# A change to a kernel

A Trainium2 kernel in raw Bass. Each change is traced through the code before it is run; then its result is given, and at the end why.

## The inputs

From the reference program:

~~~python
kernel_name = 'mk_xattn_ffn_d1_seqx_r8_0a059a'
~~~

The reference program's inputs, by name, type and shape:

~~~text
x: float32 [4, 256, 256]
ctx_1024: float32 [4, 256, 128]
L0_xattn_in_proj_w: float32 [256, 128]
L0_xattn_conv_w: float32 [256, 4]
L0_xattn_conv_b: float32 [256]
L0_xattn_x_proj_w: float32 [40, 256]
L0_xattn_dt_proj_w: float32 [256, 8]
L0_xattn_dt_proj_b: float32 [256]
L0_xattn_A_log: float32 [256, 16]
L0_xattn_D: float32 [256]
L0_ffn_Wg: float32 [256, 8]
L0_ffn_w1: float32 [8, 256, 1024]
L0_ffn_w2: float32 [8, 1024, 256]
~~~

## The kernel

This version passes the check below. Parts that the changes do not touch are left out, as marked.

~~~python
from contextlib import ExitStack
import numpy as np
import concourse.bass as bass
from concourse import mybir
F32 = mybir.dt.float32
F32R = mybir.dt.float32r
BF16 = mybir.dt.bfloat16
U32 = mybir.dt.uint32
ALU = mybir.AluOpType
ACT = mybir.ActivationFunctionType
AX = mybir.AxisListType
P = 128
B, L, DM = 4, 256, 256
DC = 128
DI, DS, TAPS, DR = 256, 16, 4, 8
EC = DI // P
T = B * L
TILES = T // P
BT = L // P
NE, TOPK, DFF = 8, 2, 1024
CAP = (5 * T * TOPK // NE + 3) // 4
SLOTS = NE * CAP
ET = (CAP + P - 1) // P
EROWS = [min(P, CAP - t * P) for t in range(ET)]
FC = DFF // P
KC = DM // P
ROW = DM + 2
# ... lines 28 to 31 left out
NCH = DTB + 1
CID, CTRI, CDST = 0, P, 2 * P
CIOTA = CDST + TILES
CBASE = CIOTA + NE
CEND = CBASE + BT * NE
NCONST = CEND + BT * NE
BC = 2 * DS
XPC = 2 * BC
WP = 4
FP = FC // WP
PAIRS = DS // 2
STEPS = B * PAIRS
DRING = 4
CASTS = 2
HRING = 3
SUMS = 2
SLOTS_DA = 2
W1_LATER = 4
EXP_SET = "natural_log_exp_and_others"
YBANK, CBANK, BBANK, WBANK, DABANK = 0, 1, 2, 3, 4
V0BANK = DABANK + 2
# ... lines 53 to 58 stand in the diff
    return slice(b * L, (b + 1) * L)
def tiles_range(b):
    return range(b * BT, (b + 1) * BT)
def tiles_of(b):
    return slice(b * BT, (b + 1) * BT)
def build(nc, x, ctx_t, inproj_t, xproj_t, dt_small, conv_w, chan, wg, w1, w2, consts, slot_numbers, sel,
          out):
    xe_dram = nc.dram_tensor("expert_rows", [SLOTS, ROW], F32, kind="Internal").ap()
    b_dram = nc.dram_tensor("b_rows", [B, DS, L], F32, kind="Internal").ap()
    with ExitStack() as ctx:
        def alloc(stack, name, shape, dt=F32):
            return stack.enter_context(nc.sbuf_tensor(name, shape, dt))
        def sb(name, shape, dt=F32):
            return alloc(ctx, name, shape, dt)
        cst = sb("cst", [P, NCONST])
        ident = cst[:, CID:CID + P]
        ch = sb("ch", [P, EC, NCH])
        x1 = sb("x1", [P, TILES, DM])
        wgs = sb("wgs", [P, KC, NE])
        w1raw = sb("w1raw", [P, KC, DFF])
        w2raw = sb("w2raw", [P, FC, DM])
        w1hi = sb("w1hi", [P, KC, DFF], F32R)
        w1lo = sb("w1lo", [P, KC, DFF], F32R)
# ... lines 82 to 109 left out
        xe = sb("xe", [P, ET, ROW])
        xrow = sb("xrow", [P, TILES, TOPK, ROW])
        meta0 = sb("meta0", [P, ET, 2])
        numbers = sb("numbers", [P, CAP])
        takes = sb("takes", [P, BT, CAP], F32R)
# ... lines 115 to 135 left out
        xnt = sm("xnt", [P, KC, BT * P])
        bsb = [sm(f"bsb{i}", [P, DS, L]) for i in range(2)]
        dbu = [sm(f"dbu{i}", [P, EC, 2, L]) for i in range(DRING)]
        h = [sm(f"h{i}", [P, EC, 2, L]) for i in range(HRING)]
        hc = [sm(f"hc{i}", [P, EC, 2, L]) for i in range(SUMS)]
        zs = w2raw
        conv0 = xnt
        spe, spl, spd, spt = [w1raw[:, i // 2, (i % 2) * EC * L:(i % 2 + 1) * EC * L].rearrange("p (c t) -> p c t", c=EC)
                              for i in range(4)]
        scan_mem.close()
        w2hi = sb("w2hi", [P, FC, DM], F32R)
        w2lo = sb("w2lo", [P, FC, DM], F32R)
        xthi = sb("xthi", [P, KC, SLOTS], F32R)
        xtlo = sb("xtlo", [P, KC, SLOTS], F32R)
        hthi = sb("hthi", [P, FC, CAP], F32R)
        htlo = sb("htlo", [P, FC, CAP], F32R)
        eot = sb("eot", [P, KC, CAP])
        eo = sb("eo", [P, ET, DM])
        so_far = sb("so_far", [P, ET, DM])
        ps = ctx.enter_context(nc.psum_tensor("ps", [P, 8, 2 * L], F32))
        y = ps[:, YBANK, :].rearrange("p (t e) -> p t e", e=DI)
        def by_chunk(bank):
            return ps[:, bank, :].rearrange("p (c t) -> p c t", c=EC)
# ... lines 159 to 165 stand in the diff
            "z_stats z_var z_rstd z_mean z_scale zs_done zt_psum zt_done wg_psum wg_done "
            "b_psum b_done c_psum da_done half_done scan_done dbu_done first_dbu mult_half mult_done ysum_done "
            "gate_done x1_done ln_var ln_eps ln_rstd ln_neg ln_scale xn_done xt_psum xt_done lg_psum top_bias top_exp "
            "oh_done pos_psum row_done rowhi_done rowlo_done gates_done slots_done scattered0 scattered1 takes_done numbers_in meta_in "
            "w1hi_done w1lo_done w2hi_done w2lo_done xet_psum xthi_done xtlo_done meta_done "
            "h_psum hthi_done htlo_done o_psum o_done r_psum last_psum so_far_set so_far_in0 so_far_in1 so_far_in2 r_done res_out x1_out dve_step").split()}
        block = ctx.enter_context(nc.Block())
        @block.sync
        def _(sp):
            sp.dma_start(ctxs[:, cols(0)], ctx_t[:, cols(0)]).then_inc(s["ctx_in0"], 16)
            sp.dma_start(xps[:], xproj_t).then_inc(s["xps_in"], 16)
            sp.dma_start(xnat[:, tiles_of(0), :], x[:, tiles_of(0), :]).then_inc(s["x_in0"], 16)
            sp.dma_start(brow[0:XPC, 0:BC], sel).then_inc(s["sel_in"], 16)
            sp.dma_start(cst[:], consts).then_inc(s["small_in"], 16)
            sp.dma_start(wgs[:], wg).then_inc(s["small_in"], 16)
            sp.dma_start(ctxs[:, L:T], ctx_t[:, L:T]).then_inc(s["ctx_in"], 16)
            sp.dma_start(xnat[:, BT:TILES, :], x[:, BT:TILES, :]).then_inc(s["x_in"], 16)
            sp.dma_start(numbers[:], slot_numbers).then_inc(s["numbers_in"], 16)
            sp.dma_start(dtb[:], dt_small[0:1, 2 * DI:3 * DI].to_broadcast([P, DI])).then_inc(s["dtb_in"], 16)
            def spread_b(b):
                sp.wait_ge(s["brow_done"], b + 1)
                sp.dma_start(b_dram[b], brow[0:DS, :]).then_inc(s["brow_out"], 16)
                sp.wait_ge(s["brow_out"], 16 * (b + 1))
                if b >= 2:
                    sp.wait_ge(s["dbu_done"], PAIRS * (b - 1) - 1)
                for name, n0, n1 in (("b_lo_in", 0 if b else 2 * CASTS, PAIRS), ("b_hi_in", PAIRS, DS)):
# ... lines 192 to 198 left out
            sp.wait_ge(s["fill_made"], 1)
            sp.dma_start(xe_dram.rearrange("(t p) r -> p t r", p=P),
                         fill[:, None, :].to_broadcast([P, SLOTS // P, ROW])).then_inc(s["xe_filled"], 16)
# ... lines 202 to 207 left out
            sp.dma_start(w1raw[:], w1[0]).then_inc(s["w1_in"], 16)
            x1_to_out(2)
            sp.wait_ge(s["zt_psum"], B)
            sp.dma_start(w2raw[:], w2[0]).then_inc(s["w2_in"], 16)
            def rows_in(e):
                sp.dma_start(xe[:, 0:2, :], xe_dram[e * CAP:e * CAP + 2 * P].rearrange("(t p) r -> p t r", p=P)).then_inc(s["xe_in"], 16)
                sp.dma_start(xe[0:EROWS[2], 2, :], xe_dram[e * CAP + 2 * P:(e + 1) * CAP]).then_inc(s["xe_in"], 16)
# ... lines 215 to 217 left out
            def w1_load(e):
                sp.wait_ge(s["w1hi_done"], WP * e)
                sp.wait_ge(s["w1lo_done"], WP * e)
                sp.dma_start(w1raw[:], w1[e]).then_inc(s["w1_in"], 16)
            w1_load(1)
            for e in range(1, NE):
                if e == 1:
                    sp.wait_ge(s["xet_psum"], KC)
                    sp.wait_ge(s["scattered1"], 16 * BT * TOPK)
                    rows_in(1)
                    sp.dma_start(meta0[:, 0:2, :], xe_dram[0:2 * P, DM:ROW].rearrange("(t p) r -> p t r", p=P)
                                 ).then_inc(s["meta_in"], 16)
                    sp.dma_start(meta0[0:EROWS[2], 2, :], xe_dram[2 * P:CAP, DM:ROW]
                                 ).then_inc(s["meta_in"], 16)
                if e > 1:
                    sp.wait_ge(s["xet_psum"], e - 1 + KC)
                    sp.wait_ge(s["meta_done"], 2 * e)
                    rows_in(e)
                    sp.wait_ge(s["h_psum"], FC * (e - 1) + W1_LATER)
                    w1_load(e)
                sp.wait_ge(s["w2hi_done"], WP * e)
                sp.wait_ge(s["w2lo_done"], WP * e)
                sp.dma_start(w2raw[:], w2[e]).then_inc(s["w2_in"], 16)
            sp.wait_ge(s["x1_out"], 16 * B)
            sp.wait_ge(s["res_out"], 16 * NE * ET)
        @block.gpsimd
        def _(pool):
            nc.gpsimd.memset(onesf[:], 1.0).then_inc(s["ones_made"], 1)
            nc.gpsimd.memset(ones[:], 1.0)
            nc.gpsimd.memset(nhalf[:], -0.5)
            nc.gpsimd.memset(fill[:, 0:DM + 1], 0.0)
            nc.gpsimd.memset(fill[:, DM + 1:ROW], DROPPED).then_inc(s["fill_made"], 1)
            def z_rstd(n, tiles):
                pool.wait_ge(s["z_stats"], n)
                nc.gpsimd.tensor_scalar(vz[:, tiles], mvz[:, tiles, 1], EPS, None, ALU.add).then_inc(s["z_var"], 1)
                pool.wait_ge(s["z_var"], n)
                nc.gpsimd.tensor_tensor(rz[:, tiles], vz[:, tiles], nhalf[:, tiles], ALU.pow
                                        ).then_inc(s["z_rstd"], 1)
                pool.wait_ge(s["z_rstd"], n)
                nc.gpsimd.tensor_tensor(pmz[:, tiles], mvz[:, tiles, 0], rz[:, tiles], ALU.mult
                                        ).then_inc(s["z_mean"], 1)
                pool.wait_ge(s["z_mean"], n)
                nc.gpsimd.tensor_scalar(nmz[:, tiles], pmz[:, tiles], -1.0, None, ALU.mult
                                        ).then_inc(s["z_scale"], 1)
            pool.wait_ge(s["inp_in"], 16)
            pool.wait_ge(s["cw_in"], 16)
            nc.gpsimd.tensor_tensor(cwb[:], cwb[:], inps[:, None, :].to_broadcast([P, TAPS, DI]), ALU.mult
                                    ).then_inc(s["cw_done"], 1)
            pool.wait_ge(s["small_in"], 32)
            z_rstd(1, tiles_of(0))
            nc.gpsimd.tensor_copy(tri[:], cst[:, CTRI:CTRI + P])
            for j in range(TILES):
                ins = nc.gpsimd.tensor_copy(xrow[:, j, :, DM + 1], cst[:, CDST + j:CDST + j + 1].to_broadcast([P, TOPK]))
            ins.then_inc(s["const_done"], 1)
            def drive(j):
                b, p = divmod(j, PAIRS)
# ... lines 274 to 276 left out
                else:
                    pool.wait_ge(s["b_lo_in" if p < PAIRS // 2 else "b_hi_in"], 16 * (b + 1))
                if j >= DRING:
                    pool.wait_ge(s["scan_done"], SLOTS_DA + j - DRING + 1)
                nc.gpsimd.tensor_tensor(
                    dbu[j % DRING][:], du[:, :, None, cols(b)].to_broadcast([P, EC, 2, L]),
                    bsb[b % 2][:, None, 2 * p:2 * p + 2, :].to_broadcast([P, EC, 2, L]), ALU.mult
                ).then_inc(s["dbu_done"], 1)
            def softplus_d(b):
                pool.wait_ge(s["sp_exp"], b + 1)
                nc.gpsimd.tensor_scalar(spd, spe, 1.0, -1.0, ALU.add, ALU.add).then_inc(s["sp_d"], 1)
# ... lines 288 to 291 left out
            def softplus_delta(b):
                pool.wait_ge(s["sp_ln"], b + 1)
                pool.wait_ge(s["sp_w"], b + 1)
                nc.gpsimd.tensor_tensor(delta[:, :, cols(b)], spl, spt, ALU.add).then_inc(s["delta_done"], EC)
            def delta_u(b):
                pool.wait_ge(s["delta_done"], EC * (b + 1))
                nc.gpsimd.tensor_tensor(du[:, :, cols(b)], delta[:, :, cols(b)], u[:, :, cols(b)], ALU.mult
                                        ).then_inc(s["du_done"], 1)
            def add_x(b):
                pool.wait_ge(s["gate_done"], b + 1)
                nc.gpsimd.tensor_tensor(x1[:, tiles_of(b), :], x1[:, tiles_of(b), :], xnat[:, tiles_of(b), :], ALU.add
                                        ).then_inc(s["x1_done"], 1)
            def row_rstd(b):
                pool.wait_ge(s["ln_var"], b + 1)
                nc.gpsimd.tensor_scalar(vx[:, tiles_of(b)], mvx[:, tiles_of(b), 1], EPS, None, ALU.add
# ... lines 307 to 320 left out
            for j in range(1, STEPS):
                b, p = divmod(j - DRING, PAIRS)
# ... lines 323 to 333 left out
                if b == 0 and p == 5:
                    z_rstd(2, slice(BT, TILES))
                if b == 2 and p in (1, 5):
                    if p == 1:
                        pool.wait_ge(s["xe_filled"], 16)
# ... lines 339 to 342 left out
            for m in range(WP):
                fs = slice(m * FP * P, (m + 1) * FP * P)
                pool.wait_ge(s["w1hi_done"], m + 1)
                nc.gpsimd.tensor_tensor(w1lo[:, :, fs], w1raw[:, :, fs], w1hi[:, :, fs].bitcast(F32),
# ... lines 347 to 350 left out
            pool.wait_ge(s["xe_in"], 32)
            for j in tiles_range(B - 1):
                send(j)
            def low_w2(e, m):
                fs = slice(m * FP, (m + 1) * FP)
                pool.wait_ge(s["w2hi_done"], WP * e + m + 1)
                nc.gpsimd.tensor_tensor(w2lo[:, fs, :], w2raw[:, fs, :], w2hi[:, fs, :].bitcast(F32),
                                        ALU.subtract).then_inc(s["w2lo_done"], 1)
            def fetch(e):
# ... lines 360 to 362 left out
                for t in range(ET):
                    nc.gpsimd.indirect_dma_start(
                        so_far[0:EROWS[t], t, :], None, out,
                        bass.IndirectOffsetOnAxis(ap=dst[0:EROWS[t], e * ET + t, :], axis=0),
                        bounds_check=T - 1, oob_is_err=False).then_inc(s[f"so_far_in{t}"], 16)
            def send_results(e):
                for t in range(ET):
                    pool.wait_ge(s["r_done"], ET * e + t + 1)
                    nc.gpsimd.indirect_dma_start(
                        out, bass.IndirectOffsetOnAxis(ap=dst[0:EROWS[t], e * ET + t, :], axis=0),
                        eo[0:EROWS[t], t, :], None, bounds_check=T - 1, oob_is_err=False
                    ).then_inc(s["res_out"], 16)
            pool.wait_ge(s["xthi_done"], KC)
# ... lines 376 to 378 left out
            for e in range(NE):
                pool.wait_ge(s["w2_in"], 16 * (e + 1))
# ... lines 381 to 387 left out
        def _(act):
            act.dma_start(inps[:], inproj_t).then_inc(s["inp_in"], 16)
            act.dma_start(ch[:], chan).then_inc(s["ch_in"], 16)
            act.dma_start(dts[:], dt_small).then_inc(s["dts_in"], 16)
# ... lines 392 to 413 left out
                if b:
                    act.wait_ge(s["delta_done"], EC * b)
                    nc.scalar.activation(spe, by_chunk(bank), ACT.Abs).then_inc(s["sp_abs"], 1)
                else:
                    for c in range(EC):
                        nc.scalar.activation(spe[:, c, :], ps[:, bank + c, 0:L], ACT.Abs,
                                             bias=ch[:, c, DTB:DTB + 1]).then_inc(s["sp_abs"], 1)
                act.wait_ge(s["sp_abs"], EC + b)
                nc.scalar.activation(spe, spe, ACT.Exp, scale=-1.0).then_inc(s["sp_exp"], 1)
            def logs(b):
                act.wait_ge(s["sp_exp"], b + 1)
                nc.scalar.activation(spl, spe, ACT.Ln, bias=1.0).then_inc(s["sp_ln"], 1)
            def z_turned(b):
                act.wait_ge(s["zt_psum"], b + 1)
                nc.scalar.activation(zst[:, tiles_of(b), :], ps[:, WBANK, :].rearrange("p (j d) -> p j d", j=BT),
                                     ACT.Copy).then_inc(s["zt_done"], 1)
            def b_copy(j, bank):
                act.wait_ge(s["b_psum"], j + 1)
                nc.scalar.activation(bsb[0][:, 2 * j:2 * j + 2, :], by_chunk(bank), ACT.Copy
                                     ).then_inc(s["b_done"], 1)
# ... lines 434 to 443 stand in the diff
                        ins = nc.scalar.activation(
                            decays(g % SLOTS_DA)[:, c, i * L + 1:(i + 1) * L],
                            delta[:, c, b * L + 1:(b + 1) * L],
                            ACT.Exp, scale=anegs[:, c, n:n + 1])
                    ins.then_inc(s["da_done"], 1)
            def x1_turned(b):
                act.wait_ge(s["xt_psum"], b + 1)
                if b:
                    act.wait_ge(s["lg_psum"], b)
                nc.scalar.activation(xnt[:], by_chunk(BBANK), ACT.Copy).then_inc(s["xt_done"], 1)
            def normalise(j):
                act.wait_ge(s["ln_scale"], j // BT + 1)
                nc.scalar.activation(xrow[:, j, :, 0:DM],
                                     x1[:, j:j + 1, :].to_broadcast([P, TOPK, DM]), ACT.Identity,
                                     bias=nmx[:, j:j + 1], scale=rx[:, j:j + 1]).then_inc(s["xn_done"], 1)
            def row_scales(b):
                act.wait_ge(s["ln_rstd"], b + 1)
                nc.scalar.activation(nrx[:, tiles_of(b)], rx[:, tiles_of(b)], ACT.Copy, scale=-1.0
                                     ).then_inc(s["ln_neg"], 1)
                act.wait_ge(s["ln_neg"], b + 1)
# ... lines 464 to 483 left out
            def split_w1(e, m):
                fs = slice(m * FP * P, (m + 1) * FP * P)
                act.wait_ge(s["w1_in"], 16 * (e + 1))
                act.wait_ge(s["h_psum"], FC * e)
                nc.scalar.activation(w1hi[:, :, fs], w1raw[:, :, fs], ACT.Copy
# ... lines 489 to 499 left out
            act.wait_ge(s["sel_in"], 16)
            nc.scalar.activation(sels[:], brow[0:XPC, 0:BC], ACT.Copy).then_inc(s["sel_done"], 1)
# ... lines 502 to 504 left out
            act.wait_ge(s["sel_done"], 1)
# ... lines 506 to 525 left out
            for g in range(STEPS):
                b, p = divmod(g, PAIRS)
# ... lines 528 to 576 left out
            def split_w2(e, m):
                fs = slice(m * FP, (m + 1) * FP)
                act.wait_ge(s["w2_in"], 16 * (e + 1))
                act.wait_ge(s["o_psum"], e)
                nc.scalar.activation(w2hi[:, fs, :], w2raw[:, fs, :], ACT.Copy).then_inc(s["w2hi_done"], 1)
            def rows_hi(e):
                act.wait_ge(s["xet_psum"], e + KC)
                nc.scalar.activation(xthi[:, :, bass.ds(e * CAP, CAP)], ps[:, 6:8, 0:CAP], ACT.Copy
                                     ).then_inc(s["xthi_done"], 1)
            def hidden_hi(e, f):
                act.wait_ge(s["h_psum"], e * FC + f + 1)
                nc.scalar.activation(hthi[:, f, :], ps[:, f % 4, 0:CAP], ACT.Relu).then_inc(s["hthi_done"], 1)
            def expert(e, first, last):
# ... lines 590 to 593 left out
                if not last:
# ... lines 595 to 600 left out
                    nc.scalar.activation(eot[:], ps[:, 4:6, 0:CAP], ACT.Copy).then_inc(s["o_done"], 1)
            for c in range(KC):
                act.wait_ge(s["xet_psum"], c + 1)
                nc.scalar.activation(xthi[:, c, 0:CAP], ps[:, 6 + c, 0:CAP], ACT.Copy
# ... lines 605 to 610 left out
        def _(pe):
            pe.wait_ge(s["ones_made"], 1)
            def keep_clock(n, bank):
                for _ in range(n):
                    nc.tensor.matmul(ps[:, bank, 0:P], onesf[:], onesf[:], start=True, stop=True)
# ... lines 616 to 618 left out
            def dt_bias(bank):
                for c in range(EC):
                    for t in range(BT):
                        nc.tensor.matmul(by_chunk(bank)[:, c, t * P:(t + 1) * P], dtb[:, c * P:(c + 1) * P], ident,
# ... lines 623 to 643 left out
            def z_turn(b):
                for n in range(2 * BT):
                    j, c = 2 * b + n // 2, n % 2
                    ins = nc.tensor.transpose(
                        ps[:, WBANK, n * P:(n + 1) * P],
                        zs[:, 2 * b + c, (j % 2) * P:(j % 2 + 1) * P], ident)
# ... lines 650 to 658 left out
            def c_cast(g):
                b, p = divmod(g, PAIRS)
# ... lines 661 to 670 left out
            def open_sums(b):
                pe.wait_ge(s["skip_done"], b + 1)
                for t in range(BT):
                    for c in range(EC):
                        ins = nc.tensor.matmul(y[:, t, c * P:(c + 1) * P], skip[:, c, t * P:(t + 1) * P], ident,
# ... lines 676 to 678 left out
            def add_state(g):
                for c in range(EC):
# ... lines 681 to 684 left out
                    for t in range(BT):
                        for i in range(2):
                            ins = nc.tensor.matmul(y[:, t, c * P:(c + 1) * P],
                                                   hc[g % SUMS][:, c, i, t * P:(t + 1) * P], ident, start=False,
                                                   stop=(g % PAIRS == PAIRS - 1), is_transpose=True,
                                                   skip_group_check=True)
                return ins
            def turn(rows, first, last):
                for c in range(KC):
                    for t in range(BT):
                        ins = nc.tensor.matmul(
                            ps[:, BBANK, (2 * c + t) * P:(2 * c + t + 1) * P],
                            rows[:, t, c * P:(c + 1) * P], ident, start=(first and c == 0 and t == 0), stop=last,
# ... lines 698 to 702 left out
            def logits(b):
                pe.wait_ge(s["wg_done"], 1)
                pe.wait_ge(s["xt_done"], b + 1)
                for t in range(BT):
                    for c in range(KC):
                        ins = nc.tensor.matmul(ps[:, BBANK, t * NE:(t + 1) * NE],
                                               xnt[:, c, t * P:(t + 1) * P], wgs[:, c, :],
                                               start=(t == 0 and c == 0), stop=(c == KC - 1),
                                               skip_group_check=True)
                ins.then_inc(s["lg_psum"], 1)
            def counts(b):
                pe.wait_ge(s["oh_done"], b + 1)
                before = ps[:, BBANK, 0:BT * NE].rearrange("p (t e) -> p t e", e=NE)
                nc.tensor.matmul(before, onesf[0:1, :], cst[0:1, CBASE:CBASE + BT * NE].rearrange("p (t e) -> p t e", e=NE),
# ... lines 717 to 727 left out
            keep_clock(6, V0BANK)
            pe.wait_ge(s["inp_in"], 16)
            pe.wait_ge(s["ctx_in0"], 16)
# ... lines 731 to 733 left out
            keep_clock(2, BBANK)
            pe.wait_ge(s["dts_in"], 16)
# ... lines 736 to 739 left out
            keep_clock(6, BBANK)
# ... lines 741 to 749 left out
            pe.wait_ge(s["xps_in"], 16)
# ... lines 751 to 753 left out
            pe.wait_ge(s["ctx_in"], 16)
            pe.wait_ge(s["cw_done"], 1)
            conv(1, 0, YBANK)
            pe.wait_ge(s["sel_done"], 1)
# ... lines 758 to 760 left out
            pe.wait_ge(s["small_in"], 32)
            pe.wait_ge(s["b_done"], 1)
            for c in range(KC):
                ins = nc.tensor.matmul(ps[:, BBANK, 0:NE], onesf[:], wgs[:, c, :], start=(c == 0),
                                       stop=(c == KC - 1))
            ins.then_inc(s["wg_psum"], 1)
            for g in range(STEPS):
                b, p = divmod(g, PAIRS)
# ... lines 769 to 789 left out
                    pe.wait_ge(s["dtb_in"], 16)
                    project(1, XBANK[1])
                    dt_bias(WBANK)
                    dt_part(1, 0, WBANK)
                    dt_part(1, 1, WBANK).then_inc(s["v_psum"], 1)
                if b >= 1 and nb < B:
                    if p == 0:
                        pe.wait_ge(s["zt_done"], b)
                        dt_bias(WBANK)
                        dt_part(nb, 0, WBANK)
                    if p == 1:
                        dt_part(nb, 1, WBANK).then_inc(s["v_psum"], 1)
                if b + 2 < B and p in (3, 4):
                    pe.wait_ge(s["sp_t"], nb + 1)
                    conv(b + 2, p - 3, WBANK)
                if p == (6, 6, 5, 1)[b]:
                    pe.wait_ge(s["zs_done"], (1, 2, 3, 3)[b])
                    if b + 2 < B:
                        pe.wait_ge(s["u_done"], EC * (b + 3))
                    elif nb < B:
                        pe.wait_ge(s["sp_t"], nb + 1)
# ... lines 811 to 817 stand in the diff
                    if b:
                        pe.wait_ge(s["slots_done"], b)
                    project(b + 2, XBANK[b + 2])
                if b >= 1 and p == (1 if b == B - 1 else 2):
                    if nb < B:
                        pe.wait_ge(s["stack_done"], nb + 1)
                        pe.wait_ge(s["brow_done"], nb + 1)
                    else:
                        pe.wait_ge(s["slots_done"], b - 1)
# ... lines 827 to 835 stand in the diff
            pe.wait_ge(s["gate_done"], B)
            turn(zst[:, tiles_of(B - 1), :], False, True).then_inc(s["xt_psum"], 1)
            keep_clock(3, DABANK)
# ... lines 839 to 844 stand in the diff
            def split_mm(out_, hi_a, lo_a, hi_b, lo_b, start, stop):
                nc.tensor.matmul(out_, hi_a, hi_b, start=start, stop=False)
                nc.tensor.matmul(out_, hi_a, lo_b, start=False, stop=False)
                return nc.tensor.matmul(out_, lo_a, hi_b, start=False, stop=stop)
            def turn_rows(e):
# ... lines 850 to 858 stand in the diff
                    for c in range(KC):
                        ins = nc.tensor.transpose(
                            ps[0:EROWS[t], 6 + t // 2, (t % 2) * DM + c * P:(t % 2) * DM + (c + 1) * P],
                            eot[:, c, t * P:t * P + EROWS[t]], ident)
                return ins
            def expert(e, first, last):
                slots = bass.ds(e * CAP, CAP)
                def hidden_part(f, c):
                    fs = slice(f * P, (f + 1) * P)
                    return split_mm(ps[:, f % 4, 0:CAP], w1hi[:, c, fs], w1lo[:, c, fs],
                                    xthi[:, c, slots], xtlo[:, c, slots], c == 0, c == KC - 1)
# ... lines 870 to 880 stand in the diff
                    pe.wait_ge(s["xthi_done"], e + KC)
                    pe.wait_ge(s["xtlo_done"], e + KC)
                for f in range(4 if first else 0, FC):
                    if f % FP == 0:
                        pe.wait_ge(s["w1hi_done"], WP * e + f // FP + 1)
                        pe.wait_ge(s["w1lo_done"], WP * e + f // FP + 1)
                    if f >= 4:
                        pe.wait_ge(s["htlo_done"], e * FC + f - 3)
                    for c in range(KC):
                        ins = hidden_part(f, c)
                    ins.then_inc(s["h_psum"], 1)
                    if f == 1 and not first:
                        pe.wait_ge(s["o_done"], e)
                        turn_results(e - 1).then_inc(s["r_psum"], 1)
                if not last and not first:
                    pe.wait_ge(s["r_done"], ET * e)
                    turn_rows(e + 1)
                def out_part(f, c):
                    cs = slice(c * P, (c + 1) * P)
                    return split_mm(ps[:, 4 + c, 0:CAP], w2hi[:, f, cs], w2lo[:, f, cs],
                                    hthi[:, f, :], htlo[:, f, :], f == 0, f == FC - 1)
                def last_part(f, t):
                    rows = slice(t * P, t * P + EROWS[t])
                    return split_mm(ps[0:EROWS[t], 4 + t, 0:DM], hthi[:, f, rows], htlo[:, f, rows],
                                    w2hi[:, f, :], w2lo[:, f, :], f == 0, f == FC - 1)
                for t in range(ET if last else 1):
                    if last and t == ET - 1:
                        pe.wait_ge(s["r_done"], ET * e)
                    for f in range(FC):
                        if first and f == 5:
                            turn_rows(1)
                        if t == 0:
                            if f % FP == 0:
                                pe.wait_ge(s["w2hi_done"], WP * e + f // FP + 1)
                                pe.wait_ge(s["w2lo_done"], WP * e + f // FP + 1)
                            pe.wait_ge(s["htlo_done"], e * FC + f + 1)
                        if last:
                            ins = last_part(f, t)
                        else:
                            for c in range(KC):
                                ins = out_part(f, c)
                    ins.then_inc(s["last_psum" if last else "o_psum"], 1)
            def take(part, c, last):
                for t in range(BT):
                    ins = nc.tensor.matmul(ps[:, 6 + c, 0:CAP], part[:, t, c * P:(c + 1) * P], takes[:, t, :],
                                           start=False, stop=(last and t == BT - 1), skip_group_check=True)
                return ins
            pe.wait_ge(s["takes_done"], BT)
            pe.wait_ge(s["rowhi_done"], BT)
            for c in range(KC):
                take(rowhi, c, False)
# ... lines 932 to 937 stand in the diff
                expert(e, False, False)
            expert(NE - 1, False, True)
        @block.vector
        def _(dve):
            linked = [0]
            def link(ins):
                linked[0] += 1
                ins.then_inc(s["dve_step"], 1)
                dve.wait_ge(s["dve_step"], linked[0])
            def open_slot(r):
                nc.vector.memset(decays(r).rearrange("p b (n t) -> p b n t", t=L)[:, :, :, 0:1], 0.0
                                 ).then_inc(s["scan_done"], 1)
            def z_stats(tiles):
                for j in tiles:
                    ins = nc.vector.bn_stats(stats[:, j, :], xnat[:, j, :])
                return ins
            def z_variance(tiles, ins):
                link(ins)
                for j in tiles:
                    ins = nc.vector.bn_aggr(mvz[:, j, :], stats[:, j, :])
# ... lines 958 to 964 left out
            def softplus_t(b, bank):
# ... lines 966 to 968 left out
                nc.vector.scalar_tensor_tensor(out=spt, in0=by_chunk(bank), scalar=0.0, in1=spe,
                                               op0=ALU.max, op1=ALU.add).then_inc(s["sp_t"], 1)
# ... lines 971 to 973 left out
            for k, c, steps in ((0, 0, 0), (0, 1, 0), (1, 0, 1), (2, 0, 3), (1, 1, 2), (3, 0, 4), (2, 1, 5), (3, 1, 6)):
                bank = (WBANK, CBANK)[c]
                tap = ch[:, c, CONVW + TAPS - 1 - k:CONVW + TAPS - k]
                if k == 0:
                    ins = nc.vector.tensor_scalar(conv0[:, c, :], ps[:, bank, 0:L], tap, None, ALU.mult)
                else:
                    dve.wait_ge(s["cv_step"], steps)
                    ins = nc.vector.scalar_tensor_tensor(
                        out=conv0[:, c, k:L], in0=ps[:, bank, 0:L - k], scalar=tap, in1=conv0[:, c, k:L],
                        op0=ALU.mult, op1=ALU.add)
                ins.then_inc(s["cv_done" if k == TAPS - 1 else "cv_step"], 1)
            dve.wait_ge(s["x_in0"], 16)
            z_variance(range(BT), z_stats(range(BT)))
            dve.wait_ge(s["a_exp"], 1)
            nc.vector.tensor_scalar(anegs[:], anegs[:], -1.0, None, ALU.mult).then_inc(s["a_neg"], 1)
            for c in range(EC):
                dve.wait_ge(s["sp_abs"], c + 1)
                nc.vector.tensor_scalar(spt[:, c, :], ps[:, V0BANK + c, 0:L], ch[:, c, DTB:DTB + 1], 0.0,
                                        ALU.add, ALU.max).then_inc(s["sp_relu"], 1)
            dve.wait_ge(s["sp_exp"], 1)
            nc.vector.tensor_scalar(spd, spe, 1.0, -1.0, ALU.add, ALU.add).then_inc(s["sp_d"], 1)
            dve.wait_ge(s["sp_relu"], EC)
            nc.vector.tensor_tensor(spt, spt, spe, ALU.add).then_inc(s["sp_t"], 1)
            dve.wait_ge(s["sp_d"], 1)
            dve.wait_ge(s["sp_t"], 1)
            nc.vector.tensor_tensor(spt, spt, spd, ALU.subtract).then_inc(s["sp_w"], 1)
            dve.wait_ge(s["sp_w"], 1)
            dve.wait_ge(s["sp_ln"], 1)
            for c in range(EC):
                nc.vector.tensor_tensor(delta[:, c, cols(0)], spl[:, c, :], spt[:, c, :], ALU.add
                                        ).then_inc(s["delta_done"], 1)
            dve.wait_ge(s["sp_relu"], EC)
            open_slot(1)
            dve.wait_ge(s["delta_done"], EC)
            nc.vector.tensor_tensor(du[:, :, cols(0)], delta[:, :, cols(0)], u[:, :, cols(0)], ALU.mult
                                    ).then_inc(s["du_done"], 1)
            dve.wait_ge(s["du_done"], 1)
            dve.wait_ge(s["b_done"], 1)
            nc.vector.tensor_tensor(
                dbu[0][:], du[:, :, None, cols(0)].to_broadcast([P, EC, 2, L]),
                bsb[0][:, None, 0:2, :].to_broadcast([P, EC, 2, L]), ALU.mult).then_inc(s["first_dbu"], 1)
            def scan(g):
                if g:
                    dve.wait_ge(s["dbu_done"], g)
                else:
# ... lines 1019 to 1024 stand in the diff
                                                 decays(g % SLOTS_DA)[:, c, :],
                                                 dbu[g % DRING][:, c].rearrange("p n t -> p (n t)"), 0.0,
                                                 ALU.mult, ALU.add).then_inc(s["scan_done" if c else "half_done"], 1)
            def mult(g):
                dve.wait_ge(s["scan_done"], SLOTS_DA + g + 1)
                dve.wait_ge(s["c_psum"], g + 1)
                if g >= SUMS:
                    dve.wait_ge(s["ysum_done"], g - SUMS + 1)
                if g < STEPS - 1:
                    nc.vector.tensor_tensor(hc[g % SUMS][:].rearrange("p c n t -> p c (n t)"),
                                            h[g % HRING][:].rearrange("p c n t -> p c (n t)"),
                                            ps[:, c_bank(g):c_bank(g) + 1, :].to_broadcast([P, EC, 2 * L]),
                                            ALU.mult).then_inc(s["mult_done"], 1)
                else:
                    for c in range(EC):
                        nc.vector.tensor_tensor(hc[g % SUMS][:, c].rearrange("p n t -> p (n t)"),
                                                h[g % HRING][:, c].rearrange("p n t -> p (n t)"),
                                                ps[:, c_bank(g), :], ALU.mult
                                                ).then_inc(s["mult_done" if c else "mult_half"], 1)
            def gate_y(b):
                dve.wait_ge(s["zt_done"], b + 1)
                dve.wait_ge(s["ysum_done"], PAIRS * (b + 1))
                rows = (zst if b == B - 1 else x1)[:, tiles_of(b), :]
                nc.vector.tensor_tensor(rows, y[:], zst[:, tiles_of(b), :], ALU.mult).then_inc(s["gate_done"], 1)
# ... lines 1049 to 1058 left out
            def choose(b):
# ... lines 1060 to 1071 left out
                nc.vector.tensor_tensor(
                    oh[:, tiles, :, :],
                    cst[:, None, None, CIOTA:CIOTA + NE].to_broadcast([P, BT, TOPK, NE]),
                    topi[:, :, 0:TOPK, None].to_broadcast([P, BT, TOPK, NE]), ALU.is_equal
                ).then_inc(s["oh_done"], 1)
            def find_key(b):
                dve.wait_ge(s["oh_done"], b + 1)
                link(nc.vector.tensor_tensor(none0[:], oh[:, tiles_of(b), 0, 0], oh[:, tiles_of(b), 1, 0], ALU.add))
                link(nc.vector.tensor_scalar(none0[:], none0[:], -FAR, FAR, ALU.mult, ALU.add))
                dve.wait_ge(s["pos_psum"], b + 1)
                at = ps[:, BBANK, 0:BT * NE].rearrange("p (t e) -> p t e", e=NE)
                link(nc.vector.tensor_tensor(key[:], at[:, :, 0], none0[:], ALU.add))
# ... lines 1084 to 1091 left out
            def place(b):
                tiles = tiles_of(b)
                dve.wait_ge(s["pos_psum"], b + 1)
                at = ps[:, BBANK, 0:BT * NE].rearrange("p (t e) -> p t e", e=NE)
                link(nc.vector.tensor_tensor(over[:], at, cst[:, CEND:CEND + BT * NE].rearrange("p (t e) -> p t e", e=NE),
                                             ALU.is_ge))
                place_of = ps[:, BBANK, PLACEAT:PLACEAT + BT * NE].rearrange("p (t e) -> p t e", e=NE)
                picked = ps[:, BBANK, PICKAT:PICKAT + BT * TOPK * NE].rearrange("p (t k e) -> p t k e", k=TOPK, e=NE)
                slot = ps[:, BBANK, SLOTAT:SLOTAT + BT * TOPK].rearrange("p (t k) -> p t k", k=TOPK)
                link(nc.vector.scalar_tensor_tensor(out=place_of, in0=over[:], scalar=DROPPED, in1=at,
                                                    op0=ALU.mult, op1=ALU.add))
                link(nc.vector.tensor_tensor(picked, oh[:, tiles, :, :],
                                             place_of[:, :, None, :].to_broadcast([P, BT, TOPK, NE]), ALU.mult))
                link(nc.vector.tensor_reduce(slot, picked, AX.X, ALU.add))
                nc.vector.tensor_copy(sloti[:, tiles, :], slot).then_inc(s["slots_done"], 1)
            def sum_weights(b):
                tiles = tiles_of(b)
                dve.wait_ge(s["top_exp"], b + 1)
                link(nc.vector.tensor_reduce(rsum[:, tiles], etop[:, tiles, :], AX.X, ALU.add))
                nc.vector.reciprocal(rsum[:, tiles], rsum[:, tiles]).then_inc(s["weights_sum"], 1)
            def low_w1(e, m):
                fs = slice(m * FP * P, (m + 1) * FP * P)
# ... lines 1114 to 1119 stand in the diff
                b, p = divmod(g, PAIRS)
                if g + 1 < STEPS:
                    scan(g + 1)
                mult(g)
                nb = b + 1
                if nb < B:
                    if p == (1 if b else 2):
                        lo_rows(nb)
                if b == 0:
                    if p == 1:
                        dve.wait_ge(s["wg_psum"], 1)
                        nc.vector.scalar_tensor_tensor(
                            out=wgs[:], in0=ps[:, BBANK:BBANK + 1, 0:NE].to_broadcast([P, KC, NE]), scalar=-1.0 / DM,
                            in1=wgs[:], op0=ALU.mult, op1=ALU.add).then_inc(s["wg_done"], 1)
                    if p == 1:
                        dve.wait_ge(s["x_in"], 16)
                    if p in (1, 2, 3):
                        ins = z_stats(range(2 * p, 2 * p + 2))
                    if p == 3:
                        z_variance(range(BT, TILES), ins)
                if b >= 1:
# ... lines 1141 to 1156 left out
            nc.vector.tensor_tensor(x1[:, tiles_of(last), :], zst[:, tiles_of(last), :], xnat[:, tiles_of(last), :],
                                    ALU.add).then_inc(s["x1_done"], 1)
# ... lines 1159 to 1163 left out
            def metas(e, first):
                if first:
                    dve.wait_ge(s["meta_in"], 32)
                else:
                    dve.wait_ge(s["xe_in"], 32 * (e + 1))
                for t0, t1, rows in ((0, 2, P), (2, 3, EROWS[2])):
                    tiles = bass.ds(e * ET + t0, t1 - t0)
                    two = meta0[0:rows, t0:t1, :] if first else xe[0:rows, t0:t1, DM:ROW]
# ... lines 1172 to 1174 left out
            def rows_lo(e):
                slots = bass.ds(e * CAP, CAP)
                dve.wait_ge(s["xthi_done"], e + KC)
                nc.vector.tensor_tensor(xtlo[:, :, slots], ps[:, 6:8, 0:CAP], xthi[:, :, slots].bitcast(F32),
                                        ALU.subtract).then_inc(s["xtlo_done"], 1)
            def hidden_lo(e, f):
                dve.wait_ge(s["hthi_done"], e * FC + f + 1)
                nc.vector.scalar_tensor_tensor(out=htlo[:, f, :], in0=ps[:, f % 4, 0:CAP], scalar=0.0,
                                               in1=hthi[:, f, :].bitcast(F32), op0=ALU.max,
                                               op1=ALU.subtract).then_inc(s["htlo_done"], 1)
            def gated_rows(e):
                dve.wait_ge(s["r_psum"], e + 1)
                for t in range(ET):
                    dve.wait_ge(s[f"so_far_in{t}"], 16 * (e + 1))
                    rows = slice(0, EROWS[t])
                    nc.vector.scalar_tensor_tensor(
                        out=eo[rows, t, :], in0=ps[rows, 6 + t // 2, (t % 2) * DM:(t % 2 + 1) * DM],
                        scalar=gates[rows, bass.ds(e * ET + t, 1), 0], in1=so_far[rows, t, :],
                        op0=ALU.mult, op1=ALU.add).then_inc(s["r_done"], 1)
            def last_rows():
                for t in range(ET):
                    dve.wait_ge(s["last_psum"], t + 1)
                    dve.wait_ge(s[f"so_far_in{t}"], 16 * NE)
                    rows = slice(0, EROWS[t])
                    nc.vector.scalar_tensor_tensor(
                        out=eo[rows, t, :], in0=ps[rows, 4 + t, 0:DM], scalar=gates[rows, (NE - 1) * ET + t:(NE - 1) * ET + t + 1, 0],
                        in1=so_far[rows, t, :], op0=ALU.mult, op1=ALU.add).then_inc(s["r_done"], 1)
            def expert(e, first, last):
                for f in range(FC):
# ... lines 1204 to 1206 left out
                    if last and f in (5, 6):
                        m = WP // 2 + f - 5
                        fs = slice(m * FP, (m + 1) * FP)
                        dve.wait_ge(s["w2hi_done"], WP * e + m + 1)
                        dve.wait_ge(s["w2lo_done"], WP * e + m)
                        nc.vector.tensor_tensor(w2lo[:, fs, :], w2raw[:, fs, :], w2hi[:, fs, :].bitcast(F32),
# ... lines 1213 to 1222 left out
            for c in range(KC):
                dve.wait_ge(s["xthi_done"], c + 1)
                nc.vector.tensor_tensor(xtlo[:, c, 0:CAP], ps[:, 6 + c, 0:CAP], xthi[:, c, 0:CAP].bitcast(F32),
                                        ALU.subtract).then_inc(s["xtlo_done"], 1)
# ... lines 1227 to 1231 left out
def kernel(x, ctx_1024, L0_xattn_in_proj_w, L0_xattn_conv_w, L0_xattn_conv_b, L0_xattn_x_proj_w,
# ... lines 1233 to 1247 left out
    consts[:, CID:CID + P] = np.eye(P)
# ... lines 1249 to 1252 left out
    consts[:, CBASE:CEND] = np.tile(CAP * np.arange(NE), BT)
    consts[:, CEND:NCONST] = np.tile(CAP * np.arange(1, NE + 1), BT)
    arrays = {
# ... lines 1256 to 1263 left out
        "w1": np.asarray(L0_ffn_w1).reshape(NE, KC, P, DFF).transpose(0, 2, 1, 3),
        "w2": np.asarray(L0_ffn_w2).reshape(NE, FC, P, DM).transpose(0, 2, 1, 3),
        "consts": consts,
        "slot_numbers": np.broadcast_to(np.arange(CAP, dtype=np.float32), (P, CAP)),
# ... lines 1268 to 1270 left out
    ins, feed = {}, {}
# ... lines 1272 to 1274 left out
        ins[name] = nc.dram_tensor("in_" + name, a.shape, mybir.dt.from_np(a.dtype), kind="ExternalInput").ap()
# ... lines 1276 to 1279 left out
~~~

## The check

Each version is built for the chip and then run in the instruction-level simulator with its race detector on. The run must end, and the outputs must be finite and agree with the reference within bounds. A version can fail by a data race, a semaphore race, a deadlock, NaN or inf, wrong values, a read of memory that it has not written, or a refusal by the build. The simulator fills memory that was never written with NaN and refuses most reads of bytes that still belong to an earlier tile.

## Change 1, to the kernel above

~~~diff
--- before.py
+++ after.py
@@ -53,6 +53,9 @@
 XBANK = [CBANK] + [BBANK] * (B - 1)
 TOPAT, PLACEAT, PICKAT, SLOTAT = 2 * BT * NE, 4 * BT * NE, 6 * BT * NE, 10 * BT * NE
 FAR = 8192.0
+HALVED = (0, 1, 3, 9, 17) + tuple(PAIRS * b + p for b in range(1, B) for p in (0, 5)) + (28, 30, 31)
+def halves(g):
+    return sum(1 for n in HALVED if n <= g)
 def c_bank(g):
     return WBANK if g == STEPS - 1 else CBANK
 def cols(b):
@@ -159,7 +162,7 @@
         def decays(r):
             return ps[:, DABANK + 2 * r:DABANK + 2 * r + 2, :]
         s = {n: ctx.enter_context(nc.semaphore(n)) for n in (
-            "ones_made ctx_in0 ctx_in inp_in dts_in xps_in x_in0 x_in small_in sel_in sel_done w1_in w2_in xe_in fill_made xe_filled "
+            "ones_made ctx_in0 ctx_in inp_in dts_in xps_in x_in0 x_in small_in sel_in sel_done w1_in w2_in xe_in fill_made xe_zeroed xe_filled "
             "cw_in ch_in cw_done const_done dtb_in skip_done opened weights_sum xe0_psum wdt_psum wdt_done cv_step cv_done conv_psum u_done "
             "xp_psum hi_done brow_done brow_out b_lo_in b_hi_in stack_done v_psum "
             "sp_abs sp_relu sp_exp sp_ln sp_d sp_t sp_w delta_done du_done a_exp a_neg "
@@ -434,10 +437,10 @@
             def decay(g):
                 b, p = divmod(g, PAIRS)
                 for c in range(EC):
-                    if c or g < SLOTS_DA:
+                    if c == 0 and g - SLOTS_DA in HALVED:
+                        act.wait_ge(s["half_done"], halves(g - SLOTS_DA))
+                    else:
                         act.wait_ge(s["scan_done"], g + 1)
-                    else:
-                        act.wait_ge(s["half_done"], g - SLOTS_DA + 1)
                     act.wait_ge(s["delta_done"], EC * b + c + 1)
                     for i in range(2):
                         n = 2 * p + i
@@ -811,7 +814,7 @@
                     else:
                         pe.wait_ge(s["zt_done"], b)
                     z_turn(b)
-                if b == B - 1 and p == 5:
+                if b == B - 1 and p == 4:
                     pe.wait_ge(s["slots_done"], B - 1)
                     turn(xnat[:, tiles_of(B - 1), :], True, False)
                 if b + 2 < B and p == 7:
@@ -827,9 +830,8 @@
                     turn_x1(b - 1)
             def place_rows(c):
                 for t in range(ET):
-                    nc.tensor.matmul(ps[:, 6 + c, t * P:t * P + EROWS[t]],
-                                     xe[0:EROWS[t], t, c * P:(c + 1) * P],
-                                     cst[0:EROWS[t], CID:CID + EROWS[t]], start=(t == 0), stop=False,
+                    nc.tensor.matmul(ps[:, 6 + c, t * P:(t + 1) * P],
+                                     xe[:, t, c * P:(c + 1) * P], ident, start=(t == 0), stop=False,
                                      is_transpose=True, skip_group_check=True)
             pe.wait_ge(s["scan_done"], SLOTS_DA + STEPS)
             keep_clock(4, DABANK)
@@ -839,6 +841,7 @@
             logits(B - 1)
             keep_clock(4, DABANK)
             counts(B - 1)
+            pe.wait_ge(s["xe_zeroed"], 1)
             pe.wait_ge(s["xe_in"], 32)
             place_rows(0)
             place_rows(1)
@@ -850,9 +853,7 @@
                 pe.wait_ge(s["xe_in"], 32 * (e + 1))
                 for c in range(KC):
                     for t in range(ET):
-                        ins = nc.tensor.transpose(ps[:, 6 + c, t * P:t * P + EROWS[t]],
-                                                  xe[0:EROWS[t], t, c * P:(c + 1) * P],
-                                                  cst[0:EROWS[t], CID:CID + EROWS[t]])
+                        ins = nc.tensor.transpose(ps[:, 6 + c, t * P:(t + 1) * P], xe[:, t, c * P:(c + 1) * P], ident)
                 ins.then_inc(s["xet_psum"], 1)
             def turn_results(e):
                 for t in range(ET):
@@ -870,11 +871,18 @@
                 if first:
                     for c in range(KC):
                         pe.wait_ge(s["xthi_done"], c + 1)
-                        pe.wait_ge(s["xtlo_done"], c + 1)
                         for f in range(4):
                             if c == 0 and f % FP == 0:
                                 pe.wait_ge(s["w1lo_done"], f // FP + 1)
-                            ins = hidden_part(f, c)
+                            fs = slice(f * P, (f + 1) * P)
+                            for k, part in enumerate((w1hi, w1lo)):
+                                nc.tensor.matmul(ps[:, f, 0:CAP], part[:, c, fs], xthi[:, c, slots],
+                                                 start=(c == 0 and k == 0), stop=False)
+                        pe.wait_ge(s["xtlo_done"], c + 1)
+                        for f in range(4):
+                            fs = slice(f * P, (f + 1) * P)
+                            ins = nc.tensor.matmul(ps[:, f, 0:CAP], w1hi[:, c, fs], xtlo[:, c, slots],
+                                                   start=False, stop=(c == KC - 1))
                             if c == KC - 1:
                                 ins.then_inc(s["h_psum"], 1)
                 else:
@@ -932,6 +940,7 @@
             pe.wait_ge(s["rowlo_done"], BT)
             for c in range(KC):
                 take(rowlo, c, True).then_inc(s["xet_psum"], 1)
+            keep_clock(3, DABANK)
             pe.wait_ge(s["slots_done"], B)
             expert(0, True, False)
             with pe.Fori(1, NE - 1) as e:
@@ -1019,6 +1028,13 @@
                     dve.wait_ge(s["first_dbu"], 1)
                 if g >= HRING:
                     dve.wait_ge(s["mult_done"], g - HRING + 1)
+                if g not in HALVED:
+                    dve.wait_ge(s["da_done"], EC * (g + 1))
+                    nc.vector.tensor_tensor_scan(h[g % HRING][:].rearrange("p c n t -> p (c n t)"),
+                                                 decays(g % SLOTS_DA).rearrange("p c t -> p (c t)"),
+                                                 dbu[g % DRING][:].rearrange("p c n t -> p (c n t)"), 0.0,
+                                                 ALU.mult, ALU.add).then_inc(s["scan_done"], 1)
+                    return
                 for c in range(EC):
                     dve.wait_ge(s["da_done"], EC * g + c + 1)
                     nc.vector.tensor_tensor_scan(h[g % HRING][:, c].rearrange("p n t -> p (n t)"),
@@ -1114,6 +1130,7 @@
                 dve.wait_ge(s["w1hi_done"], WP * e + m + 1)
                 nc.vector.tensor_tensor(w1lo[:, :, fs], w1raw[:, :, fs], w1hi[:, :, fs].bitcast(F32),
                                         ALU.subtract).then_inc(s["w1lo_done"], 1)
+            nc.vector.memset(xe[EROWS[2]:P, 2, :], 0.0).then_inc(s["xe_zeroed"], 1)
             scan(0)
             lo_rows(0)
             for g in range(STEPS):
~~~

### Trace

1. Hunks in order.
 - Constants: `HALVED` and `halves(g)` are added.
 - Semaphores: the name `xe_zeroed` is added.
 - ACT `decay(g)`: the choice between `half_done` and `scan_done`, guarding the writes to the decay banks 4 to 7.
 - PE loop: `turn(xnat...)` into BBANK (2) in the last batch moves from p = 5 to p = 4.
 - `place_rows`: the third transpose covers 128 rows of `xe`; it writes banks 6 and 7, columns 0 to 383.
 - PE: a wait on `xe_zeroed` comes before `place_rows(0)`.
 - `turn_rows`: the same widening.
 - First expert on PE: the three split products are reordered, and the `xtlo_done` wait moves below the hi passes; banks 0 to 3.
 - PE: `keep_clock(3, DABANK)` is added before `expert(0...)`, bank 4.
 - DVE `scan(g)`: one scan over both chunks when g is not in HALVED.
 - DVE: a memset of `xe[EROWS[2]:P, 2, :]` comes before `scan(0)`.

2. Sizes. T = 1024; 5·1024·2//8 = 1280, so CAP = 1283//4 = 320; ET = 3 and EROWS = [128, 128, 64]. PAIRS = 8, STEPS = 32. HALVED = {0, 1, 3, 8, 9, 13, 16, 17, 21, 24, 28, 29, 30, 31}, 14 distinct values with none doubled.

3. Counting `half_done`. Only the halved path reaches `.then_inc(s["scan_done" if c else "half_done"], 1)`, so after the first half of scan n in HALVED the value is `halves(n)`. Trip g = 2: g − 2 = 0 is halved, and the wait is for 1, met by scan 0's first half. Trip g = 5: 3 is halved, halves(3) = 3, met by 0, 1, 3. Trip g = 31: 29 is halved, halves(29) = 12, and the increments through 29 number 12. All come from one in-order engine, so no other increment can stand in early. Printed code waits on `half_done` only in `decay`.

4. Counting `scan_done`. Slots contribute SLOTS_DA = 2 through `open_slot`; the call for slot 0 is in unprinted lines. Each scan adds exactly one, on either path. After scan n the value is n + 3. `decay(g)` waits for g + 1, which is scan g − 2 finished. For g = 4 (scan 2, whole) the wait is 5 = 2 + 3. For g = 0 and 1, g − 2 is negative and not in HALVED, so `scan_done` 1 and 2 remain, as before. The readers `drive`, `mult` and `pe.wait_ge(s["scan_done"], SLOTS_DA + STEPS)` therefore keep their meaning.

5. Could ACT write a bank that DVE is still reading? After a halved scan, chunk 0 lives in its own bank (4 or 6), and `half_done` marks it read while chunk 1 reads 5 or 7. After a whole scan both chunks wait for `scan_done`. The Trainium skill's PSUM page calls collisions a matter of bank and quadrant, and these waits separate them. In the other direction, a whole scan waits for `da_done` at `EC * (g + 1)`, both chunks written; for g = 2 that is 6, and decays 0 to 2 give 6.

6. Does the whole scan leak state from chunk 0 into chunk 1? The flattened order is c, n, t, 1024 elements. ACT writes `i * L + 1:(i + 1) * L`, leaving columns 0 and 256 in each bank. `open_slot` zeroes `[:, :, :, 0:1]` of both banks. At element 512 the state is 0·state + dbu, which equals a fresh start from 0.0. The n boundary at column 256 already depended on this zero. No printed PE write touches banks 4 to 7 in the step loop; `keep_clock(.., DABANK)` comes after the scans.

7. Operand legality of the whole scan: `in0` is PSUM, `in1` and the output are SBUF, so there is one PSUM input. Each bank is 512 fp32 and `decays` takes two whole adjacent banks, so "p c t -> p (c t)" is dense. The skill's engine-details page allows reading several banks in one instruction.

8. Does the whole scan tie a knot with ACT? Old `decay(g)` waited for `scan_done` g + 1 at c = 1 anyway, and nothing lies between c = 0 and c = 1 but the exponentials. Scan g needs decay g, and decay g needs scan g − 2. The recursion descends to the opened slots. `mult_done` for h is unchanged: g − 2 for scan g, the count after mult(g − 3).

9. `xe` widening. Are partitions 64 to 127 of tile 2 defined? `nc.vector.memset(xe[EROWS[2]:P, 2, :], 0.0)` covers all 258 columns of them, starting at partition 64. Printed loads fill `xe[:, 0:2, :]` and `xe[0:EROWS[2], 2, :]`, so none overlaps the zeros. The loads for expert 0 sit in unprinted lines; `xe_in` 32 fits the same two. PE waits for `xe_zeroed` 1 before its first read, and later `turn_rows` follow on the same queue. `xe` comes from `sb`, not the `sm` space that is closed and reused.

10. PSUM effects of the widening: columns 256 to 383 lie inside the 512 of a bank. `place_rows` starts with `start=(t == 0)`, clearing the bank's bits; t = 1 and 2 then overwrite. `take` adds to 0 to 319. Columns 320 to 383 hold zeros nobody reads, as `xthi` and `xtlo` take `0:CAP`. `turn_results` uses banks 6 and 7 too, but `r_done` at `ET * e` still precedes `turn_rows(e + 1)`. The `ident` slice has 128 rows, matching 128 input rows.

11. First expert. Bank f (0 to 3) gets start at c = 0, k = 0 only; then w1lo·xthi and w1hi·xtlo add, then chunk 1 adds three more, with stop at the last. Each group has its own bank, so no start clears another's bits. The six products equal the old ones. `w1lo_done` 1 at f = 0 and 2 at f = 2 (FP = 2) imply the matching hi parts. `xtlo_done` c + 1 stands before the first xtlo read.

12. Did the old `xtlo_done` wait also protect banks 0 to 3 from late readers? Bank 0 is read by `gate_y`; `gate_done` B is waited. Bank 2 is read by `place(3)` and `find_key`; `slots_done` B and `takes_done` BT are waited before `expert(0...)`. CBANK and WBANK readers among the mults end before the last state sums that feed that gate. ACT readers precede `xthi_done`, which still guards the first matmul. Nothing printed relied on the moved wait.

13. `keep_clock(3, DABANK)` writes bank 4 after all scans; the next user is PE's own `out_part`, with start at f = 0. `onesf` was waited for at the start.

14. The turn at b = 3, p = 4, g = 28. Its guard is kept: `slots_done` 3, after `place(2)` has read BBANK, so no new race arises there. The remaining question is a deadlock: does `place(2)` need PE work issued after this point? It needs `counts(2)`, and DVE must also pass its mults up to its slot in the loop. The issue points of `logits(2)`/`counts(2)` and DVE's lines 1141 to 1156 are left out. The printed part shows `turn_x1(2)` at p = 1 in the last batch, one step earlier than in other batches, leaving three steps for the chain. This cannot be closed from print, and no printed line shows a cycle. BBANK's other printed uses in batch 3 precede it or come after the loop.

15. Weighing. Scan counts, bank ordering, zero padding and accumulation order all close. The riskiest new access is the 1024-long scan over two decay banks, closed by `dve.wait_ge(s["da_done"], EC * (g + 1))` and the zeros from `open_slot`. The residual risk is a stall at g = 28 in unprinted scheduling. The forecast is a pass.

Verdict before the run: it passes the check (chance of passing: 83 in 100).

### Result

The version passed the check. It also gave the right result on a Trainium2 chip.

## Why change 1 passed

A near version failed with a data race:

~~~text
RaceCondition: Serialization hazard (Pool instruction with Q7 core 4 writing SBUF partitions 64-79 then Pool instruction with Q7 core 0 writing SBUF partitions 64-79): the earlier instruction is Pool instruction #7 and engine Pool is only synchronized with Pool instructions through #4 when the current instruction issues; two Q7 cores both reading, or both writing, the same 16 SBUF partitions at the same time can corrupt data and hang the Pool engine (seen on trn2 hardware). Make the Pool engine wait for the earlier instruction's completion before it issues the current one.
Earlier instruction:
I-185 :  PL Memset out=[dt.float32@nhalf_set:[[8, 128], [1, 8]]] mode=Const constant=3204448256 
[cut]
~~~

From that version to this one (the hunks that bear on the fault; 3 others are left out):

~~~diff
--- before.py
+++ after.py
@@ -249,5 +249,4 @@
             nc.gpsimd.memset(ones[:], 1.0)
             nc.gpsimd.memset(nhalf[:], -0.5)
-            nc.gpsimd.memset(xe[EROWS[2]:P, 2, :], 0.0).then_inc(s["xe_zeroed"], 1)
             nc.gpsimd.memset(fill[:, 0:DM + 1], 0.0)
             nc.gpsimd.memset(fill[:, DM + 1:ROW], DROPPED).then_inc(s["fill_made"], 1)
@@ -1127,4 +1131,5 @@
                 nc.vector.tensor_tensor(w1lo[:, :, fs], w1raw[:, :, fs], w1hi[:, :, fs].bitcast(F32),
                                         ALU.subtract).then_inc(s["w1lo_done"], 1)
+            nc.vector.memset(xe[EROWS[2]:P, 2, :], 0.0).then_inc(s["xe_zeroed"], 1)
             scan(0)
             lo_rows(0)
~~~

The change widens the transposes to `xe[:, t, c * P:(c + 1) * P]`, so they now also read rows `EROWS[2]` to P of tile 2 (partitions 64 to 127), and this version zeroes those rows. The easiest place to break was the engine that zeroes them. Here it is the Vector engine: `nc.vector.memset(xe[EROWS[2]:P, 2, :], 0.0).then_inc(s["xe_zeroed"], 1)`, with `pe.wait_ge(s["xe_zeroed"], 1)` before `place_rows(0)`. The printed loads touch only `xe[:, 0:2, :]` and `xe[0:EROWS[2], 2, :]`.

The near version issued the same memset on Pool, right after `nc.gpsimd.memset(nhalf[:], -0.5)`. The message names that `nhalf` memset as the earlier instruction. The later one is cut off, but in it core 0 writes 64-79, so it starts at partition 64. The Pool instruction right after `nhalf` in that version is the `xe` memset, which starts there; core 4 may still be writing 64-79 for `nhalf`. No wait stood between them.

The deciding rule is in the message: two Q7 cores must not write the same 16 partitions at once. The Trainium skill's GPSIMD page adds that consecutive Pool instructions are no barrier between cores. In the kernel before the change, the memsets at the head of the Pool queue give no sign of a start other than 0. The Vector engine has no such cores.

The whole-chunk scan holds by `dve.wait_ge(s["da_done"], EC * (g + 1))` and the columns that `open_slot` zeroes.

The trace in hindsight. The forecast was right. Step 9 closed the access that the near version got wrong, by bytes and by the `xe_zeroed` wait, but never asked which engine may issue a memset starting at partition 64. Step 15 ranked the long scan riskiest instead.

Step 8 is inexact: "nothing lies between c = 0 and c = 1 but the exponentials" omits the `delta_done` wait for `EC * b + 1` at c = 0. The earlier `scan_done` wait still needs only scan g − 2, so no cycle follows.

The counts recount correctly: CAP 320, 14 halved steps, halves(29) = 12.

The doubt of step 14, a stall at g = 28, is settled for this version by the run; it rested on left-out lines, as did parts of steps 4, 9 and 12.

To carry over. When a change adds a Pool instruction whose operand starts at a partition other than 0, count the Q7 cores from that start and look for a wait between it and the neighbouring Pool instructions on the same partitions; here the pad written on the Vector engine needed only its own semaphore to the reader, since no printed load overlaps it.
